# A change to a kernel

A Trainium2 kernel in Tile. Each change is traced through the code before it is run; then its result is given, and at the end why.

## The inputs

The reference program's inputs, by name, type and shape:

~~~text
x: float32 [4, 8, 512, 512]
L0_conv_Wq: float32 [512, 512]
L0_conv_bnq_g: float32 [512]
L0_conv_bnq_b: float32 [512]
L0_conv_bnq_m: float32 [512]
L0_conv_bnq_v: float32 [512]
L0_conv_Wk: float32 [512, 512]
L0_conv_bnk_g: float32 [512]
L0_conv_bnk_b: float32 [512]
L0_conv_bnk_m: float32 [512]
L0_conv_bnk_v: float32 [512]
L0_conv_Wv: float32 [512, 512]
L0_conv_bnv_g: float32 [512]
L0_conv_bnv_b: float32 [512]
L0_conv_bnv_m: float32 [512]
L0_conv_bnv_v: float32 [512]
L0_conv_Wp: float32 [512, 512]
L0_conv_bnp_g: float32 [512]
L0_conv_bnp_b: float32 [512]
L0_conv_bnp_m: float32 [512]
L0_conv_bnp_v: float32 [512]
L0_conv_bias_table: float32 [1023, 8]
L0_conv_gate_scale: float32 [512]
L0_conv_gate_shift: float32 [512]
L1_conv_w: float32 [8, 1, 13, 13]
L2_conv_weight: float32 [8, 8, 3, 3]
L2_conv_bias: float32 [8]
L3_conv_weight: float32 [8, 8, 3, 3]
L3_conv_bias: float32 [8]
~~~

## The kernel

This version passes the check below. Parts that the changes do not touch are left out, as marked.

~~~python
import math
from contextlib import ExitStack
import numpy as np
import concourse.bass as bass
import concourse.tile as tile
from concourse import bass_isa, mybir
from concourse._compat import with_exitstack
from concourse.masks import make_identity
F32 = mybir.dt.float32
BF16 = mybir.dt.bfloat16
F16 = mybir.dt.float16
F32R = mybir.dt.float32r
# ... lines 13 to 15 left out
PSUM = bass.MemoryType.PSUM
P = 128
T, B, N, D, H = 4, 8, 512, 512, 8
DH = D // H
NC = N // P
SQ = 32
G = 4
PAIR = B // G
EPS = 1e-5
MAX_Q = 127.0
ROUND = 12582912.0
K1, R1 = 13, 6
PH, NV = 4, D // 4
W1_IN, W1_OUT = 28, 16
W1_N = N // W1_OUT
X1_R, X1_U = N + 2 * R1, (D + 2 * R1) // PH
SHIFTS = 4
# ... lines 33 to 62 stand in the diff
    slide = np.zeros((K1, PH, W1_IN + W1_OUT - 1, PH), np.float32)
    for d in range(K1):
        slide[d, np.arange(PH), W1_OUT - 1 + d, np.arange(PH)] = 1
    eye = np.zeros((P // PH, PH, SHIFTS, W1_OUT, PH), np.float32)
# ... lines 67 to 79 stand in the diff
    x_in = i["x"]
    x1d = [[tc.dram_tile([X1_R, PH * X1_U], F32, name=f"x1_{t}_{b}") for b in range(B)] for t in range(T)]
    x2d = [tc.dram_tile([N * B, D], F32, name=f"x2_{t}") for t in range(T)]
    const = ctx.enter_context(tc.tile_pool(name="const", bufs=1))
    small = ctx.enter_context(tc.tile_pool(name="small", bufs=2))
    n_c = i["c128"].shape[1] - SHIFTS * M1
    c128 = const.tile([P, n_c], F32, name="c128")
    nc.gpsimd.dma_start(c128, i["c128"][:, :n_c])
    at = 0
    def part(n):
# ... lines 90 to 97 stand in the diff
    avg = const.tile([P, P], F32, name="avg")
    nc.vector.memset(avg, 1.0 / n_half)
    avg_quarter = const.tile([P, P], F32, name="avg_quarter")
    nc.vector.memset(avg_quarter, 0.5 / n_half)
    avg_same = const.tile([P, P], F32, name="avg_same")
    neg_half = const.tile([P, 4 * G], F32, name="neg_half")
    nc.vector.memset(neg_half, -0.5)
    def group_steps(stats, n_groups, n, mask, weights, psum, name, n_each=D // 2, bufs=2):
        mean, m2 = stats[:, :, :, 1], stats[:, :, :, 2]
        gs = [P, n_groups]
        buf = small.tile([P, n_groups, n], F32, tag="gbuf", name=f"gbuf_{name}")
        part_sum = small.tile(gs, F32, tag="gsum", name=f"gsum_{name}")
        m = small.tile(gs, F32, tag=f"gmean_{bufs}", name=f"gmean_{name}", bufs=bufs)
        r = small.tile(gs, F32, tag=f"grstd_{bufs}", name=f"grstd_{name}", bufs=bufs)
        masks = mask.unsqueeze(1).to_broadcast([P, n_groups, n]) if mask is not None else None
        def over_partitions(src):
            nc.vector.tensor_reduce(part_sum, src, AX.X, ALU.add)
            yield
            ps = psum.tile(gs, F32, tag="misc", name=f"gps_{name}")
            nc.tensor.matmul(ps, lhsT=weights, rhs=part_sum, start=True, stop=True)
            yield
            return ps
        if mask is None:
            nc.vector.tensor_copy(m, (yield from over_partitions(mean)))
        else:
            nc.vector.tensor_mul(buf, mean, masks)
            nc.vector.tensor_copy(m, (yield from over_partitions(buf)))
        nc.vector.tensor_sub(buf, mean, m.unsqueeze(2).to_broadcast([P, n_groups, n]))
        nc.vector.tensor_mul(buf, buf, buf)
        nc.vector.scalar_tensor_tensor(
            buf, m2, 1.0 / n_each, buf, op0=ALU.mult, op1=ALU.add
        )
        if mask is not None:
            nc.vector.tensor_mul(buf, buf, masks)
        nc.vector.tensor_scalar_add(r, (yield from over_partitions(buf)), EPS)
        nc.gpsimd.tensor_tensor(r, r, neg_half[:, :n_groups], op=ALU.pow)
        return m, r
    def group_stats(*args, **kwargs):
        steps = group_steps(*args, **kwargs)
        while True:
            try:
                next(steps)
            except StopIteration as end:
# ... lines 141 to 147 stand in the diff
        m, r = group_stats(
            st1[g].rearrange("p t b c k (h z) -> p t (b c k h) z", z=3), T, PAIR * NC * 4, None,
            avg_quarter, psum, f"x1_{g}", n_each=D // 4,
        )
        nc.vector.tensor_copy(r1[:, g, :], r)
# ... lines 153 to 158 stand in the diff
        )
    nc.vector.tensor_scalar_mul(avg_same, same, 1.0 / n_half)
# ... lines 161 to 177 stand in the diff
        layer1.group(0)
        for g in range(1, G):
            if g == 1:
                with ExitStack() as behind:
# ... lines 182 to 194 stand in the diff
):
    nc = tc.nc
    half_scale = 0.5 / math.sqrt(D)
    ps_mm = s.enter_context(tc.tile_pool(name="ps_mm", bufs=4, space=PSUM))
    ps_b = s.enter_context(tc.tile_pool(name="ps_b", bufs=2, space=PSUM))
    ps_1 = s.enter_context(tc.tile_pool(name="ps_1", bufs=1, space=PSUM))
    wpool = s.enter_context(tc.tile_pool(name="w0", bufs=1))
    n_x1 = W1_N * X1_U
    wv = shared.tile([P, NC * D], F32, tag="v", name="w_v")
    wkq = shared.tile([P, max(2 * NC * D, n_x1)], F32, tag="kq", name="w_kq")
    wT = {
        n: w.rearrange("p (c d) -> p c d", c=NC)
        for n, w in (("v", wv), ("k", wkq[:, : NC * D]), ("q", wkq[:, NC * D : 2 * NC * D]))
    }
    eye = shared.tile([K1_P, SHIFTS, M1], F32, name="eye")
    c_twice = {n: wpool.tile([P, D], F32, name=f"c2_{n}") for n in "vkp"}
    toep = [wpool.tile([P, H, NC * P + N - P], BF16, name=f"toep_{j}") for j in range(3)]
    wpT = [wpool.tile([P, NC, D], F32R, name=f"wp_{j}") for j in range(2)]
    cols = wpool.tile([P, len(COLS), NC], F32, name="cols")
    a_half = wpool.tile([P, 4, NC], F32, name="a_half")
    c_half = wpool.tile([P, 4, NC], F32, name="c_half")
    xp = s.enter_context(tc.tile_pool(name="x0", bufs=6))
    xqp = s.enter_context(tc.tile_pool(name="xq0", bufs=1))
    small0 = s.enter_context(tc.tile_pool(name="s0", bufs=4))
    x1p = s.enter_context(tc.tile_pool(name="x1p", bufs=2))
    state = s.enter_context(tc.tile_pool(name="state", bufs=1))
    work = s.enter_context(tc.tile_pool(name="work", bufs=1))
    def load_weights(n, engine):
        rows = i[f"wT_{n}"].rearrange("(q c a) e -> q a c e", c=NC, a=SQ)
        for q in range(P // SQ):
            engine.dma_start(wT[n][q * SQ : (q + 1) * SQ], rows[q])
    nc.scalar.dma_start(cols.rearrange("p a b -> p (a b)"), i["cols"])
    bn = cols[:, :16, :].rearrange("p (n s) c -> p n s c", s=4)
    def batch_norms():
        neg_half = wpool.tile([P, 4, NC], F32, name="nh0")
# ... lines 230 to 235 left out
        nc.vector.scalar_tensor_tensor(
            c, bn[:, :3, 2, :], -1.0, a_half[:, :3, :], op0=ALU.mult, op1=ALU.mult
        )
        op = nc.vector.scalar_tensor_tensor(
            c, bn[:, :3, 1, :], 0.5, c, op0=ALU.mult, op1=ALU.add
        )
        return op.ins
    def as_rows_of(cols):
        n = cols.shape[1]
        ps = ps_mm.tile([n, P], F32, tag="mm", name="ps_rows")
        nc.tensor.transpose(ps, cols, ident)
        rows = wpool.tile([4 * NC, P], F32, tag="rows", name="rows", bufs=2)
        nc.scalar.copy(rows[:n], ps)
        return rows[:n]
    def along_free(rows, j):
        n = rows.shape[0]
        ps = ps_mm.tile([P, D], F32, tag="mm", name="ps_free")
        for c in range(NC):
            at = NC * j + c
# ... lines 255 to 261 left out
    def prepare_in(n):
        j = "qkvp".index(n)
        scale = along_free(a_rows, j)
# ... lines 265 to 268 left out
    def split_bias():
        n_e = n_h // 3
        parts = tc.dram_tile([3, H * n_h], BF16, name="bias_parts")
        src = state.tile([3 * H, n_e], F32, tag="h_o", name="bias_table")
        nc.scalar.dma_start(src, bass.AP(i["table"].tensor, 0, [[n_e, 3 * H], [1, n_e]]))
        part = state.tile([3 * H, 3, n_e], BF16, tag="h_p", name="bias_part")
# ... lines 275 to 299 left out
    def prepare_out(wp32):
        gate_scale, gate_shift = cols[:, 16, :], cols[:, 17, :]
        shift = ps_1.tile([P, NC], F32, tag="misc", name="shift")
# ... lines 303 to 315 left out
        scale = work.tile([P, D], F32, tag="v", name="scale_p", bufs=3)
# ... lines 317 to 329 left out
    def load_x(b, t, name):
        got = []
        for c in range(NC):
            xt = xp.tile([P, D], F32, tag="x", name=f"{name}_{b}_{t}_{c}")
# ... lines 334 to 336 left out
    def load_quarters(b, t):
        xt = xqp.tile([P, N // SQ, P], F32, tag="xq", name=f"xq_{b}_{t}")
        rows = x_in[t, b].rearrange("(j s) (q f) -> q s j f", s=SQ, f=P)
# ... lines 340 to 342 left out
    def as_rows(xt):
        flat = xt.rearrange("p j f -> p (j f)")
# ... lines 345 to 372 left out
    def potential(ps, n, c, t):
        before = c_twice[n] if t == 0 else h_of[n][:, c, :]
# ... lines 375 to 395 left out
    def project_in(n, c, xn, got, t):
        ps = ps_mm.tile([P, D], F32, tag="mm", name="ps_in")
        cut = slice(c * P, (c + 1) * P)
        for k in range(NC):
            lhsT, rhs = (wT["q"][:, k, cut], xn[k]) if n == "q" else (xn[k][:, cut], wT[n][:, k, :])
            mm = nc.tensor.matmul(ps, lhsT=lhsT, rhs=rhs, start=k == 0, stop=k == NC - 1)
# ... lines 402 to 410 left out
        kv = ps_1.tile([P, NC, P], F32, tag="misc", name="ps_kv")
# ... lines 412 to 452 left out
    def project_out(so, c, xt, b, t):
        dst = x1d[t][b]
        last = D + 2 * R1 - 1
        ps = ps_mm.tile([P, D], F32, tag="mm", name="ps_out")
# ... lines 457 to 464 left out
        by_phase = xt.rearrange("p (v g) -> p g v", g=PH)
# ... lines 466 to 483 left out
        flat = x1.rearrange("p f u -> p (f u)")
        at = R1 + c * P
# ... lines 486 to 493 left out
    last = len(steps) - 1
    norms, xs, xns = {}, {}, {}
    potentials = []
    def statistics(g, t, pair, xt):
        key = g, t
# ... lines 499 to 503 left out
    def transpose(n, k):
        if n <= last:
            b, t = steps[n]
            if k == 0:
                m, r = norms[b // PAIR, t]
                flat = xs[n].rearrange("p j f -> p (j f)")
# ... lines 510 to 513 left out
    def load(n):
        if n <= last:
            xs[n] = load_quarters(*steps[n])
# ... lines 517 to 521 left out
    def start_layer1():
        band = shared.tile([K1_P, W1_OUT, B, SHIFTS, PH], F32, tag="v", name="band1")
# ... lines 524 to 542 left out
    first = []
    h_of = {n: state.tile([P, NC, N], F32, tag=f"h_{n}", name=f"h_{n}") for n in "vkq"}
    for n in range(-1, last + 1):
# ... lines 546 to 564 left out
        for a, name in enumerate("vkq"):
            for c in range(NC):
                if n + 1 <= last:
                    did = project_in(name, c, xns[n + 1], spikes, steps[n + 1][1])
# ... lines 569 to 595 left out
def bands1(tc, i, band1d, w_sum, eye, psum, state):
    nc = tc.nc
    n_s = SHIFTS * PH
    n_w, n_p = K1 + 2 * (PH - 1), K1 * PH
    scratch = state.tile([P, 2 * P + B * n_w + PH * n_p + B], F32, tag="h_p", name="bands1")
    at = 0
    def part(n_part, n):
        nonlocal at
        at += n
        return scratch[:n_part, at - n : at]
    zeros, band = part(K1_P, P), part(n_p, P)
    w1 = part(K1, B * n_w).rearrange("k (c d) -> k c d", c=B)
    c13 = part(K1, PH * n_p).rearrange("k (f j) -> k f j", f=PH)
    rows = part(K1, B)
# ... lines 610 to 613 left out
    taps = w1[:, :, PH - 1 : PH - 1 + K1]
# ... lines 615 to 621 left out
    ps = psum.tile([n_p, P], F32, tag="mm", name="ps_band")
# ... lines 623 to 629 left out
    row = W1_OUT * P
# ... lines 631 to 636 left out
    ps = psum.tile([P, B], F32, tag="mm", name="ps_sum")
    nc.tensor.matmul(ps, lhsT=zeros[:K1, :], rhs=rows, start=True, stop=True)
    nc.vector.tensor_copy(w_sum, ps)
def load_image(nc, xt, src):
    row, n_half = PH * X1_U, W1_N // 2
# ... lines 642 to 649 left out
def image_bands(nc, bt, band, b, r, eye):
    for z in range(SHIFTS):
        split = [x.rearrange("p (r o) -> p r o", o=PH) for x in (bt[:, z, :], eye[:, z, :])]
# ... lines 653 to 655 left out
class Layer1:
    def __init__(
        self, s, tc, x1d, x2d, avg, group_steps, r1, mr1, st2, m2, r2, most, w_sum, head, ps_1, pool
    ):
        nc = tc.nc
        self.__dict__.update(
            nc=nc, x1d=x1d, x2d=x2d, avg=avg, group_steps=group_steps, r1=r1, mr1=mr1, st2=st2, m2=m2,
            r2=r2, most=most, ps_1=ps_1, w_sum=w_sum,
# ... lines 664 to 670 left out
    def image(self, g, b, t, off):
# ... lines 672 to 674 left out
        if (b, t) == (0, 0):
            xt, bt = self.head
        else:
            xt = self.xp.tile([K1_P, W1_N, X1_U], F32, tag="x", name=f"x1_{b}_{t}")
# ... lines 679 to 682 left out
        for a in range(n_half // N_PS1):
            ps = self.ps_c.tile([P, N_PS1 * NV], F32, tag="conv", name="ps_conv1")
            for z in range(SHIFTS):
                for q in range(2):
                    w0 = q * n_half + a * N_PS1
                    mm = nc.tensor.matmul(
# ... lines 689 to 695 left out
            at = b % PAIR
            nc.vector.bn_stats(self.st2[:, t, b, a, :], xo[:, a, :])
            for end, op in ((hi, ALU.max), (lo, ALU.min)):
                args = end[:, t, at, a : a + 1], xo[:, a, :], AX.X, op
                if (b, t, a) == (B - 1, T - 1, n_half // N_PS1 - 1):
                    self.last_ends.append(args)
                else:
                    op = nc.vector.tensor_reduce(*args)
        if (b, t) == (0, 0):
            self.started = mm.ins, op.ins
        dst = self.x2d[t]
        for q in range(2):
            for f in range(PH):
                engine = nc.gpsimd if f % 2 else nc.scalar
                engine.dma_start(
                    bass.AP(
                        dst.tensor, dst.offset + (q * n_half * W1_OUT * B + b) * D + f * NV,
                        [[B * D, W1_OUT], [W1_OUT * B * D, n_half], [1, NV]],
                    ),
                    xo[q * M1 + f : (q + 1) * M1 : PH, :, :].rearrange("p a (w v) -> p (a w) v", v=NV),
                )
    def group(self, g):
        nc = self.nc
        n_a = W1_N // 2 // N_PS1
        self.ends[g] = [
            self.bp.tile([P, T, PAIR, n_a], F32, tag=name, name=f"{name}_{g}") for name in ("hi", "lo")
        ]
        for b in range(g * PAIR, (g + 1) * PAIR):
            off = self.bp.tile([P, T], F32, tag="off", name=f"off_{b}")
            nc.vector.tensor_scalar(
                off, self.mr1[:, g, :], self.w_sum[:, b : b + 1], -1.0, op0=ALU.mult, op1=ALU.mult
            )
            for t in range(T):
                self.image(g, b, t, off)
                if g > 0 and b % PAIR == 0 and t == 0:
                    self.next_norm(g - 1)
    def next_norm(self, g):
        nc = self.nc
        n_a = W1_N // 2 // N_PS1
        steps = self.group_steps(
            self.st2[:, :, g * PAIR : (g + 1) * PAIR].rearrange(
                "p t b k (h z) -> p t (b k h) z", z=3
            ),
            T, PAIR * n_a * 2, None, self.avg, self.ps_1, f"x2_{g}",
        )
        while True:
            try:
                next(steps)
                if g == G - 1 and self.last_ends:
                    nc.vector.tensor_reduce(*self.last_ends.pop(0))
                next(steps)
            except StopIteration as end:
                m, r = end.value
                break
        nc.vector.tensor_copy(self.m2[:, :, g], m)
        nc.vector.tensor_copy(self.r2[:, :, g], r)
        every = [P, T, PAIR * n_a]
        hi, lo = (x.rearrange("p t b a -> p t (b a)") for x in self.ends.pop(g))
        nc.vector.tensor_sub(hi, hi, m.unsqueeze(2).to_broadcast(every))
        nc.vector.tensor_sub(lo, m.unsqueeze(2).to_broadcast(every), lo)
# ... lines 756 to 809 stand in the diff
    nc.vector.tensor_reduce(sw, wall, AX.X, ALU.max, apply_absolute_value=True)
    nc.vector.reciprocal(sw, sw)
    nc.vector.tensor_scalar_mul(sw, sw, MAX_Q)
# ... lines 813 to 859 stand in the diff
    ps_2 = s.enter_context(pool("ps_q", 3, space=PSUM))
    ps_3 = s.enter_context(pool("ps_r", 4, space=PSUM))
    wpool = s.enter_context(pool("w2", 2))
    one = wpool.tile([P, 1], F32, name="most_1")
    nc.vector.tensor_reduce(one, most, AX.X, ALU.max)
    ps = ps_1.tile([1, P], F32, tag="misc", name="ps_most")
    nc.tensor.transpose(ps, one, ident)
    top = wpool.tile([1, 1], F32, name="top")
    nc.vector.tensor_reduce(top, ps, AX.X, ALU.max)
    nc.vector.reciprocal(top, top)
    nc.vector.tensor_scalar_mul(top, top, MAX_Q)
    ones = wpool.tile([1, P], F32, name="ones_1")
    nc.vector.memset(ones, 1.0)
    ps = ps_1.tile([P, 1], F32, tag="misc", name="ps_top")
    nc.tensor.matmul(ps, lhsT=ones, rhs=top, start=True, stop=True)
    sx = wpool.tile([P, 1], F32, name="sx")
    nc.vector.tensor_copy(sx, ps)
    nc.vector.tensor_mul(w["inv"], sx, w["sw"])
    nc.vector.reciprocal(w["inv"], w["inv"])
    for mine, src in ((w["m"], m2), (w["r"], r2)):
        own = wpool.tile([P, T, G], F32, tag="own", name="own")
        nc.vector.tensor_mul(own, src, ind.unsqueeze(1).to_broadcast([P, T, G]))
        nc.vector.tensor_reduce(mine, own, AX.X, ALU.add)
    nc.vector.tensor_scalar_mul(w["r"], w["r"], sx)
# ... lines 884 to 988 stand in the diff
        ks = slice(ks.start, ks.stop, ks.step)
        total, squares = (w["sums"][t % 2][:, j, ks] for j in range(2))
        nc.vector.tensor_scalar_mul(total, total, 1.0 / D)
        for h in range(2):
            nc.vector.tensor_copy(st3[:, ks, 3 * h + 1], total)
        nc.vector.tensor_scalar(total, total, w["m"][:, t : t + 1], None, op0=ALU.subtract)
        nc.vector.tensor_mul(total, total, total)
        nc.vector.scalar_tensor_tensor(
            total, total, -1.0 * D, squares, op0=ALU.mult, op1=ALU.add
        )
        for h in range(2):
            nc.vector.tensor_scalar_mul(st3[:, ks, 3 * h + 2], total, 0.5)
# ... lines 1001 to 1096 stand in the diff
    a = {k: np.asarray(v) for k, v in inputs.items()}
    c128, c13, c24 = shape_constants()
    taps = (2, 1, 3, 0)
    arrays = {
        "x": a["x"],
        **{f"wT_{n}": a[f"L0_conv_W{n}"].T for n in "qkvp"},
        "cols": np.stack([a[n] for n in COLS]).reshape(len(COLS), NC, P).transpose(2, 0, 1).reshape(P, -1),
        "table": a["L0_conv_bias_table"].T,
        "w1": a["L1_conv_w"][:, 0].transpose(1, 0, 2).reshape(K1, B * K1),
        "w2": a["L2_conv_weight"].transpose(taps).reshape(3 * B, 3 * B),
        "w3": a["L3_conv_weight"].transpose(taps).reshape(3 * B, 3 * B),
        "b2": np.tile(a["L2_conv_bias"], W2_ROWS)[:, None],
        "b3": np.tile(a["L3_conv_bias"], W2_ROWS)[:, None],
        "c128": c128,
        "c13": c13,
        "c24": c24,
    }
    arrays = {k: np.ascontiguousarray(v) for k, v in arrays.items()}
    nc = bacc.Bacc("TRN2", target_bir_lowering=False, num_devices=1)
    aps = {
        k: nc.dram_tensor(f"in_{k}", v.shape, F32, kind="ExternalInput").ap()
        for k, v in arrays.items()
    }
    out = nc.dram_tensor("out_0", (T, B, N, D), F32, kind="ExternalOutput").ap()
    with tile.TileContext(nc) as tc:
        network(tc, aps, out)
    got = run_bass_kernel_spmd(nc, [{f"in_{k}": v for k, v in arrays.items()}], core_ids=[0])
    return got.results[0]["out_0"]
~~~

## The check

Each version is built for the chip and then run in the instruction-level simulator with its race detector on. The run must end, and the outputs must be finite and agree with the reference within bounds. A version can fail by a data race, a semaphore race, a deadlock, NaN or inf, wrong values, a read of memory that it has not written, or a refusal by the build. The simulator fills memory that was never written with NaN and refuses most reads of bytes that still belong to an earlier tile. Tile gives a tile its slot at its first write; tiles of one tag take their slots in the order in which the code first writes them, while other ready work may be reordered; a deadlock over slots is found when the kernel is built. The race detector takes semaphore waits and drains, with what follows from them, as order. Queue order serves between TensorE's matmuls and transposes, except in the row-tile case below; on another engine it does not order a compute instruction's write after an earlier compute instruction's read, whatever the distance. It also counts as data races, when nothing orders them, two engines on one PSUM bank and 32-partition quadrant, reads included; two matmuls from different row tiles of one tiling mode into one bank and quadrant; and two Pool instructions in which different Q7 cores both read or both write the same 16 partitions, the cores being counted from each operand's start partition. A wait on an engine's compute instruction covers its earlier compute instructions. Most reads of SBUF or PSUM bytes last written under another tensor's name are refused, padding included.

## Change 1, to the kernel above

~~~diff
--- before.py
+++ after.py
@@ -33,30 +33,18 @@
 K1_P, M1 = W1_IN * PH, W1_OUT * PH
 N_PS1 = 4
 W2_ROWS = 16
-W_IN, W_STEP, W_ALL = 8, 6, 85
-N_PAIRS = (W_ALL + 3) // 4
-W2_N = 2 * N_PAIRS - 1
-HALF = P // 2
+OCT, QUAD = 8, 4
+HALF, QP = P // 2, P // 4
+W2_N = N // W2_ROWS
+N_PREP = W2_N // 2 + 1
+N_3 = W2_N // 2 + 1
 LAG = 3
-RING = 23 + LAG
-def place(q):
-    p, c = divmod(q, 4)
-    return p, c // 2, (c % 2) ^ (c // 2)
-def windows(k):
-    p, j = divmod(k, 2)
-    every = [(a, 4 * p + 2 * j + (a ^ j)) for a in range(2)]
-    return [(a, q) for a, q in every if q < W_ALL]
-def valid(q):
-    return 0 if q == 0 else 1, W_IN if q == W_ALL - 1 else W_IN - 1
+RING = W2_N + 2 * LAG + 5
 BN = [f"L0_conv_bn{n}_{s}" for n in "qkvp" for s in "gbmv"]
 COLS = BN + ["L0_conv_gate_scale", "L0_conv_gate_shift"]
 def shape_constants():
     p = np.arange(P)
     block = (p[:, None] // DH == p[None, :] // DH).astype(np.float32)
-    mask2 = np.zeros((2, W_IN, B, W2_N, 2), np.float32)
-    for k in range(W2_N):
-        for a, q in windows(k):
-            mask2[a, slice(*valid(q)), :, k] = 1
     group = p % B // PAIR
     ind = (group[:, None] == np.arange(G)).astype(np.float32)
     same = (group[:, None] == group[None, :]).astype(np.float32)
@@ -67,13 +55,19 @@
     for o in range(W1_OUT):
         for f in range(PH):
             eye[o + R1, (f + R1) % PH, (f + R1) // PH, o, f] = 1
-    c128 = np.concatenate(
-        [block, same, ind, mask2.reshape(P, -1), eye.reshape(P, -1)], 1
-    )
-    c24 = np.zeros((3, B, 2 * W_IN + 1, B), np.float32)
-    for dy in range(3):
-        c24[dy, np.arange(B), W_IN - 1 + dy, np.arange(B)] = 1
-    return c128, slide.reshape(K1, -1), c24.reshape(3 * B, -1)
+    inside = (p // B != OCT - 1).astype(np.float32)[:, None]
+    c128 = np.concatenate([block, same, ind, inside, eye.reshape(P, -1)], 1)
+    def rows(n, first_out, slots):
+        into = np.zeros((3, B, 2, n, n, B), np.float32)
+        for o in range(n):
+            for k in range(2):
+                for i, row in enumerate(slots):
+                    dy = row + k * n - (o + first_out) + 1
+                    if 0 <= dy < 3:
+                        into[dy, np.arange(B), k, o, i, np.arange(B)] = 1
+        return into.reshape(3 * B, -1)
+    c24 = np.concatenate([rows(OCT, 0, [*range(OCT - 1), -1]), rows(QUAD, 1, range(QUAD))], 1)
+    return c128, slide.reshape(K1, -1), c24
 @with_exitstack
 def network(ctx: ExitStack, tc: tile.TileContext, i: dict, out: bass.AP):
     nc = tc.nc
@@ -90,8 +84,7 @@
         nonlocal at
         at += n
         return c128[:, at - n : at]
-    block, same, ind = part(P), part(P), part(G)
-    mask2 = part(W2_N * 2)
+    block, same, ind, inside = part(P), part(P), part(G), part(1)
     ident = const.tile([P, P], F32, name="ident")
     make_identity(nc, ident)
     n_half = PAIR * N * 2
@@ -141,7 +134,6 @@
                 return end.value
     r1 = const.tile([P, G, T], F32, name="r1")
     mr1 = const.tile([P, G, T], F32, name="mr1")
-    st1 = [const.tile([P, T, PAIR, NC, 2, 6], F32, name=f"st1_{g}") for g in range(G)]
     band1d = tc.dram_tile([K1_P, W1_OUT * B * SHIFTS * PH], F32, name="band1d")
     w_sum = const.tile([P, B], F32, name="w_sum")
     def norm1(g, psum):
@@ -153,6 +145,7 @@
         nc.vector.tensor_mul(mr1[:, g, :], m, r)
     first = ctx.enter_context(ExitStack())
     shared = first.enter_context(tc.tile_pool(name="shared", bufs=1))
+    st1 = [shared.tile([P, T, PAIR, NC, 2, 6], F32, name=f"st1_{g}") for g in range(G)]
     with ExitStack() as s:
         head = layer0(
             s, tc, i, x_in, x1d, ident, block, avg, group_stats, st1, norm1, band1d, r1, w_sum, shared
@@ -161,17 +154,19 @@
     def pool(name, bufs=1, **where):
         return tc.tile_pool(name=name, bufs=bufs, reuse_waits="tile", **where)
     late = ctx.enter_context(pool("late", side="right"))
-    st2 = late.tile([P, T, B, W1_N // 2 // N_PS1, 6], F32, name="st2")
     m2 = late.tile([P, T, G], F32, name="m2")
     r2 = late.tile([P, T, G], F32, name="r2")
     most = late.tile([P, G], F32, name="most")
     early = {
-        "x": ctx.enter_context(pool("x2", 9, side="right")),
+        "x": ctx.enter_context(pool("x2", 7, side="right")),
         "y": ctx.enter_context(pool("y2", 2, side="right")),
-        "o": ctx.enter_context(pool("o3", 10, side="right")),
+        "o": ctx.enter_context(pool("o3", 6, side="right")),
     }
     with ExitStack() as s:
         ps_1 = s.enter_context(pool("ps_2", space=PSUM))
+        st2 = s.enter_context(pool("st2")).tile(
+            [P, T, B, W1_N // 2 // N_PS1, 6], F32, name="st2"
+        )
         layer1 = Layer1(
             s, tc, x1d, x2d, avg, group_steps, r1, mr1, st2, m2, r2, most, w_sum, head, ps_1, pool
         )
@@ -182,13 +177,13 @@
                     for op in layer1.started:
                         behind.enter_context(tc.issue_after(op))
                     norm1(G - 1, ps_1)
-                    w23 = weights23(tc, i, late, early["y"], ps_1, ident)
+                    w23 = weights23(tc, i, late, early, ps_1, ident, inside)
             layer1.group(g)
         layer1.next_norm(G - 1)
     first.close()
     with ExitStack() as s:
         layers23(
-            s, tc, x2d, out, ident, ind, mask2, avg_same, group_steps, m2, r2, most, w23, early, pool
+            s, tc, x2d, out, ident, ind, avg_same, group_steps, m2, r2, most, w23, early, pool
         )
 def layer0(
     s, tc, i, x_in, x1d, ident, block, avg, group_stats, st1, norm1, band1d, r1, w_sum, shared
@@ -756,54 +751,52 @@
         nc.vector.tensor_tensor(hi, hi, lo, op=ALU.max)
         nc.vector.tensor_mul(hi, hi, r.unsqueeze(2).to_broadcast(every))
         nc.vector.tensor_reduce(self.most[:, g : g + 1], hi, AX.XY, ALU.max)
-def weights23(tc, i, pool, scratch, ps_1, ident):
+def weights23(tc, i, pool, early, ps_1, ident, inside):
     nc = tc.nc
     def col(name, n=1):
         return pool.tile([P, n], F32, name=name)
     n_taps = 3 * B
+    n2, n3 = 2 * OCT * HALF, 2 * QUAD * QP
     w = {}
-    parts = scratch.tile([P, 2, D], F32, tag="y", name="parts")
-    c24 = parts[:n_taps, 0, : i["c24"].shape[1]]
-    nc.scalar.dma_start(c24, i["c24"])
-    w2, w3, below = (parts[:n_taps, 1, j * n_taps : (j + 1) * n_taps] for j in range(3))
+    into = early["x"].tile([P, 2, D], F32, tag="x", name="into2")
+    into2 = into.rearrange("p n d -> p (n d)")[:n_taps, :n2]
+    nc.scalar.dma_start(into2, i["c24"][:, :n2])
+    parts = early["y"].tile([P, 2, D], F32, tag="y", name="parts")
+    into3 = parts[:n_taps, 0, :n3]
+    nc.scalar.dma_start(into3, i["c24"][:, n2 : n2 + n3])
+    w2, w3 = parts[:n_taps, 1, :n_taps], parts[:n_taps, 1, n_taps : 2 * n_taps + B]
     nc.scalar.dma_start(w2, i["w2"])
-    nc.scalar.dma_start(w3, i["w3"])
-    inner = parts[:, 1, P : P + 3 * HALF // 2].bitcast(BF16)
+    nc.scalar.dma_start(w3[:, :n_taps], i["w3"])
+    nc.vector.tensor_copy(w3[:, n_taps:], ident[:n_taps, B : 2 * B])
     w["b2"], b3 = col("b2"), col("b3")
     nc.scalar.dma_start(w["b2"], i["b2"])
     nc.scalar.dma_start(b3, i["b3"])
     w["b23"] = col("b23")
     nc.vector.tensor_add(w["b23"], w["b2"], b3)
-    def banded(taps, band, name, firsts):
-        for b, first in enumerate(firsts):
-            ps = ps_1.tile([P, W_IN, n_taps], F32, tag="misc", name=f"ps_{name}")
-            for row in range(W_IN):
-                at = (W_IN - first - row) * B
-                for a in range(2):
+    def banded(into, taps, n, band, name):
+        size, n_c = n * B, taps.shape[1]
+        for k in range(2):
+            ps = ps_1.tile([P, n, n_c], F32, tag="misc", name=f"ps_{name}")
+            for o in range(n):
+                at = (k * n + o) * size
+                for g in range(P // size):
                     nc.tensor.matmul(
-                        ps[a * HALF : (a + 1) * HALF, row, :], lhsT=c24[:, at : at + HALF],
+                        ps[g * size : (g + 1) * size, o, :], lhsT=into[:, at : at + size],
                         rhs=taps, start=True, stop=True,
                     )
-            for dx in range(3):
+            for x in range(n_c // B):
                 nc.vector.tensor_copy(
-                    band[:, b, dx, :].rearrange("p (r c) -> p r c", c=B),
-                    ps[:, :, dx * B : (dx + 1) * B],
-                )
-        return band
-    band3 = pool.tile([P, 2, 3, HALF], F32, name="band3")
-    w["band3"] = banded(w3, band3, "band3", (-1, 1))
-    w["sum3"] = pool.tile([P, 2, HALF], F32, name="sum3")
+                    band[:, k, x, :].rearrange("p (o c) -> p o c", c=B),
+                    ps[:, :, x * B : (x + 1) * B],
+                )
+    band3 = pool.tile([P, 2, 4, QP], F32, name="band3")
+    banded(into3, w3, QUAD, band3, "band3")
+    w["band3"] = band3[:, :, :3, :]
+    w["sum3"] = pool.tile([P, 2, QP], F32, name="sum3")
     nc.vector.tensor_add(w["sum3"], band3[:, :, 0, :], band3[:, :, 1, :])
     nc.vector.tensor_add(w["sum3"], w["sum3"], band3[:, :, 2, :])
-    w["eye3"] = pool.tile([P, 2, 3, HALF], F32, name="eye3")
-    nc.vector.memset(w["eye3"], 0.0)
-    nc.vector.tensor_add(
-        w["eye3"][:, 0, 1, B:], ident[:, : HALF - B], ident[:, HALF : P - B]
-    )
-    nc.vector.tensor_add(
-        w["eye3"][:, 1, 1, : HALF - B], ident[:, B:HALF], ident[:, HALF + B :]
-    )
-    wall = scratch.tile([P, 2, D], F32, tag="y", name="wall")
+    w["eye3"] = band3[:, :, 3, :]
+    wall = early["y"].tile([P, 2, D], F32, tag="y", name="wall")
     wall = wall.rearrange("p n d -> p (n d)")[:, : n_taps * n_taps]
     nc.scalar.dma_start(wall, bass.AP(i["w2"].tensor, 0, [[0, P], [1, n_taps * n_taps]]))
     w["sw"] = sw = col("sw")
@@ -813,47 +806,20 @@
     nc.vector.tensor_scalar_mul(w2, w2, sw[:n_taps])
     nc.vector.tensor_scalar(w2, w2, MAX_Q, -MAX_Q, op0=ALU.min, op1=ALU.max)
     nc.vector.tensor_scalar(w2, w2, ROUND, ROUND, op0=ALU.add, op1=ALU.subtract)
-    w["band2"] = band2 = pool.tile([P, 2, 3, P], BF16, name="band2")
-    nc.gpsimd.memset(band2, 0.0)
-    inner = banded(w2, inner.rearrange("p (b x m) -> p b x m", b=1, x=3), "inner2", (0,))
-    nc.vector.tensor_copy(below, w2)
-    nc.vector.memset(below[: 2 * B, :], 0.0)
-    ps = ps_1.tile([P, 2, n_taps], F32, tag="misc", name="ps_outer2")
-    for a in range(2):
-        half = slice(a * HALF, (a + 1) * HALF)
-        at = (W_IN - W_STEP) * B
-        nc.tensor.matmul(
-            ps[half, 0, :], lhsT=c24[:B, at : at + HALF], rhs=w2[:B, :], start=True, stop=True
-        )
-        at = (W_STEP + 1) * B
-        nc.tensor.matmul(
-            ps[half, 1, :], lhsT=c24[:, at : at + HALF], rhs=below, start=True, stop=True
-        )
-    for a in range(2):
-        half = slice(a * HALF, (a + 1) * HALF)
-        nc.vector.tensor_copy(
-            band2[half, :, :, half],
-            inner[half, 0, :, :].unsqueeze(1).to_broadcast([HALF, 2, 3, HALF]),
-        )
-        for j in range(2):
-            at = (1 - a) * HALF + (0 if j == a else HALF - B)
-            nc.vector.tensor_copy(
-                band2[half, j, :, at : at + B],
-                ps[half, 0 if j == a else 1, :].rearrange("p (x c) -> p x c", c=B),
-            )
+    w["band2"] = band2 = pool.tile([P, 3, 3, HALF], BF16, name="band2")
+    banded(into2, w2, OCT, band2, "band2")
+    nc.vector.tensor_scalar_mul(band2[:, 2], band2[:, 0], inside)
     w["xq"] = [pool.tile([P, 2, PH + 2, NV], BF16, name=f"xq_{j}") for j in range(3)]
     for xq in w["xq"]:
         nc.gpsimd.memset(xq, 0.0)
     w["st3"] = [pool.tile([P, W2_N, 6], F32, name=f"st3_{j}") for j in range(2)]
-    for st3 in w["st3"]:
-        nc.gpsimd.memset(st3, 0.0)
     w["sums"] = [pool.tile([P, 2, W2_N], F32, name=f"sums_{j}") for j in range(2)]
     w["inv"] = col("inv")
     w["m"], w["r"] = col("m_own", T), col("r_own", T)
     w["mr"] = col("mr_own", T)
     return w
 def layers23(
-    s, tc, x2d, out, ident, ind, mask2, avg_same, group_steps, m2, r2, most, w, early, pool
+    s, tc, x2d, out, ident, ind, avg_same, group_steps, m2, r2, most, w, early, pool
 ):
     nc = tc.nc
     ps_1 = s.enter_context(pool("ps_3", space=PSUM))
@@ -884,105 +850,135 @@
     nc.vector.scalar_tensor_tensor(
         w["mr"], w["m"], -1.0, w["r"], op0=ALU.mult, op1=ALU.mult
     )
-    x3 = s.enter_context(pool("x3")).tile([P, 2 * RING, D + 2], F32, name="x3")
-    def by_phase(x):
-        return x.rearrange("p (g v) -> p g v", g=PH)
-    def tiles(p):
-        return [k for k in (2 * p, 2 * p + 1) if k < W2_N]
-    def slot(t, p):
-        return 2 * ((t * N_PAIRS + p) % RING)
+    x3 = s.enter_context(pool("x3")).tile([P, RING, PH + 2, NV], F32, name="x3")
+    free, slots, edged = list(range(RING)), {}, set()
     ahead, ready = {}, {}
+    def rows_of(t, row, n, n_p):
+        src = x2d[t]
+        return bass.AP(
+            src.tensor, src.offset + row * B * D, [[D, n_p], [W2_ROWS * B * D, n], [1, D]]
+        )
     def load(t, p):
         ahead[t, p] = xt = early["x"].tile([P, 2, D], F32, tag="x", name=f"x2_{t}_{p}")
-        src = x2d[t]
-        first, second = (dict(windows(k)) for k in (2 * p, 2 * p + 1))
-        for a, q in first.items():
-            n = 2 if a in second else 1
-            step = second[a] - q if n == 2 else 1
+        first = 2 * p * W2_ROWS
+        if p in (0, N_PREP - 1):
+            nc.gpsimd.memset(xt[QP:HALF, 0, :], 0.0)
+        if p == N_PREP - 1:
+            nc.sync.dma_start(xt[HALF - B : HALF, :1, :], rows_of(t, first - 1, 1, B))
+            return
+        for a in range(2):
+            end = (a + 1) * HALF
             nc.sync.dma_start(
-                xt[a * HALF : (a + 1) * HALF, :n, :],
-                bass.AP(
-                    src.tensor, src.offset + q * W_STEP * B * D,
-                    [[D, HALF], [step * W_STEP * B * D, n], [1, D]],
-                ),
+                xt[a * HALF : end - B, :, :], rows_of(t, first + a * OCT, 2, HALF - B)
             )
-    def tiles_apart(t, p, n):
-        return [slice(j, j + 1) for j in range(n)] if (t, p) == (0, 0) else [slice(0, n)]
+            j = 1 if p == 0 and a == 0 else 0
+            nc.sync.dma_start(
+                xt[end - B : end, j:, :],
+                rows_of(t, first + a * OCT - 1 + j * W2_ROWS, 2 - j, B),
+            )
+    def part_of(p):
+        return (slice(QP, HALF), slice(0, 1)) if p == N_PREP - 1 else (slice(0, P), slice(0, 2))
+    def tiles_apart(t, p):
+        tiles = part_of(p)[1]
+        return [slice(j, j + 1) for j in range(2)] if (t, p) == (0, 0) else [tiles]
     def normalise(t, p):
-        n, n_p = len(tiles(p)), HALF * len(windows(tiles(p)[-1]))
-        x = ahead.pop((t, p))[:n_p, :n, :]
+        own = part_of(p)[0]
+        x = ahead.pop((t, p))
         y = early["y"].tile([P, 2, D], F32, tag="y", name="y2")
-        for j in tiles_apart(t, p, n):
+        for j in tiles_apart(t, p):
             op = nc.scalar.activation(
-                y[:n_p, j, :], x[:, j, :], AF.Identity, bias=w["mr"][:n_p, t : t + 1],
-                scale=w["r"][:n_p, t : t + 1],
+                y[own, j, :], x[own, j, :], AF.Identity, bias=w["mr"][own, t : t + 1],
+                scale=w["r"][own, t : t + 1],
             )
-        ready[t, p] = x, y[:n_p, :n, :]
+        if p < N_PREP - 1:
+            for a in range(2):
+                end = (a + 1) * HALF
+                nc.scalar.dma_start(
+                    x[end - B : end, :, :],
+                    rows_of(t, 2 * p * W2_ROWS + (a + 1) * OCT - 1, 2, B),
+                )
+        ready[t, p] = x, y
         return op.ins
     def quantise(t, p):
         x, y = ready[t, p]
-        n_p, n, _ = y.shape
-        xq = w["xq"][(t * N_PAIRS + p) % 3][:n_p, :n]
-        for j in tiles_apart(t, p, n):
+        own, n = part_of(p)
+        xq = w["xq"][(t * N_PREP + p) % 3]
+        if p == N_PREP - 1:
+            nc.gpsimd.memset(xq[:QP, 0], 0.0)
+        for j in tiles_apart(t, p):
             op = nc.vector.tensor_scalar(
-                xq[:, j, 1 : PH + 1, :].rearrange("p n g v -> p n (g v)"), y[:, j, :], ROUND, ROUND,
-                op0=ALU.add, op1=ALU.subtract,
+                xq[own, j, 1 : PH + 1, :].rearrange("p n g v -> p n (g v)"), y[own, j, :], ROUND,
+                ROUND, op0=ALU.add, op1=ALU.subtract,
             )
-        nc.gpsimd.tensor_copy(xq[:, :, 0, 1:], xq[:, :, PH, : NV - 1])
-        nc.gpsimd.tensor_copy(xq[:, :, PH + 1, : NV - 1], xq[:, :, 1, 1:])
+        nc.gpsimd.tensor_copy(xq[own, n, 0, 1:], xq[own, n, PH, : NV - 1])
+        nc.gpsimd.tensor_copy(xq[own, n, PH + 1, : NV - 1], xq[own, n, 1, 1:])
         ready[t, p] = x, xq
         return op.ins
     def by_sums(t):
-        return range(0 if t == 0 else 1, W2_N - 1, 1 if t == 0 else 2)
+        return range(0 if t == 0 else 1, W2_N, 1 if t == 0 else 2)
+    def token(size):
+        ps = ps_1.tile([P, 1], F32, tag="misc", name="token")
+        own = w["band2"][:size, 0, 0, :]
+        return nc.tensor.matmul(
+            ps[:size, :], lhsT=own[:, :size], rhs=own[:, :1], start=True, stop=True
+        ).ins
+    def products2(ps, t, k, dx, last):
+        halves = [slice(a * HALF, (a + 1) * HALF) for a in range(2)]
+        for a, half in enumerate(halves):
+            kind, j, b = 0, k, a
+            if last:
+                kind, j, b = 1, k + a, 1 - a
+            elif k == 0 and a == 0:
+                kind = 2
+            xq = ready[t, j // 2][1]
+            mm = nc.tensor.matmul(
+                ps[half, :], lhsT=w["band2"][halves[b], kind, dx, :],
+                rhs=xq[halves[b], j % 2, dx : dx + PH, :],
+                start=dx == 0 and not last, stop=dx == 2 and last, skip_group_check=True,
+            )
+        return mm
+    open2 = {}
     def layer2(t, p):
-        ks = tiles(p)
-        n_p = HALF * len(windows(ks[-1]))
-        x, xq = ready.pop((t, p))
-        s0 = slot(t, p)
+        for k in (2 * p, 2 * p + 1) if p < N_PREP - 1 else (W2_N,):
+            if k < W2_N:
+                open2[k] = ps_2.tile([P, D], F32, tag="conv2", name="ps_conv2")
+            for dx in range(3):
+                if k < W2_N:
+                    mm = products2(open2[k], t, k, dx, False)
+                if k > 0:
+                    if dx == 0:
+                        token(HALF)
+                    mm = products2(open2[k - 1], t, k - 1, dx, True)
+            token(HALF)
+            if k > 0:
+                evict2(t, k - 1, open2.pop(k - 1))
+        if p > 0:
+            del ready[t, p - 1]
+        if p == N_PREP - 1:
+            del ready[t, p]
+        return mm.ins
+    def evict2(t, k, ps):
+        x = ready[t, k // 2][0][:, k % 2, :]
+        slots[t, k] = free.pop(0)
+        own = x3[:, slots[t, k], :, :]
         st3 = w["st3"][t % 2]
-        for j, k in enumerate(ks):
-            ps = ps_2.tile([P, D], F32, tag="conv2", name="ps_conv2")
-            for dx in range(3):
-                mm = nc.tensor.matmul(
-                    ps[:n_p, :], lhsT=w["band2"][:n_p, j, dx, :n_p],
-                    rhs=xq[:, j, dx : dx + PH, :], start=dx == 0, stop=dx == 2,
-                )
-            own = x3[:n_p, s0 + j, 1 : D + 1]
-            sums = w["sums"][t % 2][:, :, k : k + 1]
-            summed = k in by_sums(t)
-            done["DVE"] = nc.vector.scalar_tensor_tensor(
-                own.rearrange("p (v g) -> p g v", g=PH), by_phase(ps[:n_p, :]), w["inv"][:n_p],
-                by_phase(x[:, j, :]), op0=ALU.mult, op1=ALU.add,
-                accum_out=sums[:, 0, :] if summed else None,
+        inner = own[:, 1 : PH + 1, :].rearrange("p g v -> p (g v)")
+        sums = w["sums"][t % 2][:, :, k : k + 1]
+        summed = k in by_sums(t)
+        done["DVE"] = nc.vector.scalar_tensor_tensor(
+            inner, ps, w["inv"], x, op0=ALU.mult, op1=ALU.add,
+            accum_out=sums[:, 0, :] if summed else None,
+        ).ins
+        if summed:
+            square = wpool.tile([P, D], BF16, tag="square", name="square")
+            done["ACT"] = nc.scalar.activation(
+                square, inner, AF.Square, bias=w["m"][:, t : t + 1], scale=-1.0,
+                accum_out=sums[:, 1, :],
             ).ins
-            if summed:
-                square = wpool.tile([P, D], BF16, tag="square", name="square")
-                done["ACT"] = nc.scalar.activation(
-                    square, own, AF.Square, bias=w["m"][:, t : t + 1], scale=-1.0,
-                    accum_out=sums[:, 1, :],
-                ).ins
-            else:
-                done["DVE"] = nc.vector.bn_stats(st3[:n_p, k, :], own).ins
-        return mm.ins
-    pairs = x3[:, :, 1 : D + 1].rearrange("p (n j) d -> p n j d", j=2)
-    def halos(t, p0, p1):
-        for c in (0, 2):
-            first = max(p0, 1) if c == 0 else p0
-            n = min(p1, (W_ALL - c + 3) // 4) - first
-            _, j, a = place(c)
-            before, j_b, a_b = place(c + 3)
-            for q0, q1, n_q in split(t, first, n, before - 1):
-                here = pairs[a * HALF : (a + 1) * HALF, q0 : q0 + n_q, j, :]
-                there = pairs[a_b * HALF : (a_b + 1) * HALF, q1 : q1 + n_q, j_b, :]
-                end = (W_IN - 1) * B
-                yield here[:B], there[W_STEP * B : (W_STEP + 1) * B]
-                yield there[end : end + B], here[B : 2 * B]
-    def split(t, p, n, back):
-        while n > 0:
-            q0, q1 = slot(t, p) // 2, slot(t, p + back) // 2
-            now = min(n, RING - q0, RING - q1)
-            yield q0, q1, now
-            n, p = n - now, p + now
+        else:
+            done["DVE"] = nc.vector.bn_stats(st3[:, k, :], inner).ins
+        nc.gpsimd.tensor_copy(own[:, 0, 1:], own[:, PH, : NV - 1])
+        nc.gpsimd.tensor_copy(own[:, PH + 1, : NV - 1], own[:, 1, 1:])
     def norm3(t):
         st3 = w["st3"][t % 2]
         ks = by_sums(t)
@@ -1001,96 +997,143 @@
         st3 = st3.rearrange("p k (h z) -> p (k h) z", z=3)
         nc.vector.tensor_scalar_add(st3[:, :, 1], st3[:, :, 1], w["b2"])
         m, r = yield from group_steps(
-            st3.unsqueeze(1), 1, W2_N * 2, mask2, avg_same, ps_1, f"x3_{t}"
+            st3.unsqueeze(1), 1, W2_N * 2, None, avg_same, ps_1, f"x3_{t}"
         )
         zero = wpool.tile([P, 1], F32, tag="zero", name="zero")
         nc.vector.tensor_sub(zero, m, w["b2"])
-        band = wpool.tile([P, 2, 3, HALF], F32, tag="band", name="band_t")
-        nc.vector.scalar_tensor_tensor(
-            band, w["band3"], r, w["eye3"], op0=ALU.mult, op1=ALU.add
-        )
+        band = wpool.tile([P, 2, 3, QP], F32, tag="band", name="band_t")
+        nc.vector.tensor_scalar_mul(band, w["band3"], r)
+        nc.vector.tensor_add(band[:, :, 1, :], band[:, :, 1, :], w["eye3"])
         scaled = wpool.tile([P, 1], F32, tag="scaled", name="scaled")
         nc.vector.tensor_mul(scaled, zero, r)
         yield
+        pad = wpool.tile([P, PH + 2, NV], F32, tag="pad", name="pad")
+        nc.gpsimd.tensor_copy(
+            pad.rearrange("p g v -> p (g v)"), zero.to_broadcast([P, (PH + 2) * NV])
+        )
         ps = ps_1.tile([P, 1], F32, tag="misc", name="ps_const")
-        for a in range(2):
-            half = slice(a * HALF, (a + 1) * HALF)
-            nc.tensor.matmul(
-                ps[half, :], lhsT=w["sum3"][half, a, :], rhs=scaled[half, :], start=True, stop=True
-            )
+        for g in range(P // QP):
+            own = slice(g * QP, (g + 1) * QP)
+            for k in range(2):
+                nc.tensor.matmul(
+                    ps[own, :], lhsT=w["sum3"][own, k, :], rhs=scaled[own, :],
+                    start=k == 0, stop=k == 1,
+                )
         const = wpool.tile([P, 1], F32, tag="const", name="const")
         nc.vector.tensor_sub(const, w["b23"], ps)
-        norms[t] = zero, band, const
+        norms[t] = zero, band, const, pad
         yield
-    def layer3(t, p, zero, band, const):
-        ks = tiles(p)
-        s0 = slot(t, p)
-        n_p = HALF * len(windows(ks[-1]))
-        edge = x3[:n_p, s0 : s0 + len(ks), 0 : D + 2 : D + 1]
-        nc.gpsimd.tensor_copy(edge, zero[:n_p].unsqueeze(2).to_broadcast([n_p, len(ks), 2]))
-        ps = [ps_3.tile([P, D], F32, tag="conv3", name="ps_conv3") for _ in ks]
+    def banks3(i):
+        got, first_low = [], QUAD * (N_3 - 2) + 2
+        if i < N_3 - 1:
+            first = QUAD * (i - 1) + 2
+            got.append([(q, c) for c, q in enumerate(range(first, first + QUAD)) if q >= -1])
+        k = N_3 - 2 + i
+        got.append([(QUAD * k + c, c) for c in range(QUAD) if QUAD * k + c >= first_low])
+        return got
+    def quad_of(t, q):
+        k, g = divmod(q, QUAD)
+        if 0 <= k < W2_N:
+            return x3[g * QP : (g + 1) * QP, slots[t, k]], g
+        return norms[t][3][g * QP : (g + 1) * QP], g
+    def edge(t, i):
+        zero = norms[t][0]
+        for quads in banks3(i):
+            for q, _ in quads:
+                for k in (q // QUAD, (q + 1) // QUAD):
+                    if 0 <= k < W2_N and (t, k) not in edged:
+                        edged.add((t, k))
+                        flat = x3[:, slots[t, k]].rearrange("p g v -> p (g v)")
+                        n = (PH + 2) * NV
+                        nc.gpsimd.tensor_copy(flat[:, 0 : n : n - 1], zero.to_broadcast([P, 2]))
+    def products3(banks, n, dx, last):
+        t, i = divmod(n, N_3)
+        band = norms[t][1]
+        for ps, quads in zip(banks, banks3(i)):
+            for q, c in quads:
+                src, g = quad_of(t, q + last)
+                mm = nc.tensor.matmul(
+                    ps[c * QP : (c + 1) * QP, :],
+                    lhsT=band[g * QP : (g + 1) * QP, int(last), dx, :],
+                    rhs=src[:, dx : dx + PH, :],
+                    start=dx == 0 and not last, stop=dx == 2 and last, skip_group_check=True,
+                )
+        return mm
+    open3 = {}
+    def layer3(n):
+        t, i = divmod(n, N_3)
+        if n < T * N_3:
+            if i == 0:
+                edge(t, 0)
+            if i + 1 < N_3:
+                edge(t, i + 1)
+            open3[n] = [
+                ps_3.tile([P, D], F32, tag="conv3", name="ps_conv3") for _ in banks3(i)
+            ]
         for dx in range(3):
-            for j, k in enumerate(ks):
-                for a, q in windows(k):
-                    half = slice(a * HALF, (a + 1) * HALF)
-                    b = 1 if q == W_ALL - 1 else a ^ j
-                    mm = nc.tensor.matmul(
-                        ps[j][b * HALF : (b + 1) * HALF, :], lhsT=band[half, b, dx, :],
-                        rhs=x3[half, s0 + j, dx : dx + D],
-                        start=dx == 0, stop=dx == 2,
-                    )
-        for j, k in enumerate(ks):
-            q = 4 * p + 2 * j
-            used = slice(HALF if q == W_ALL - 1 else 0, P)
+            if n < T * N_3:
+                mm = products3(open3[n], n, dx, False)
+            if n > 0:
+                if dx == 0:
+                    token(QP)
+                mm = products3(open3[n - 1], n - 1, dx, True)
+        token(QP)
+        if n > 0:
+            evict3(*divmod(n - 1, N_3), open3.pop(n - 1))
+        return mm.ins
+    def evict3(t, i, banks):
+        const = norms[t][2]
+        for ps, quads in zip(banks, banks3(i)):
             o = early["o"].tile([P, D], F32, tag="o", name="o3")
-            nc.scalar.activation(o[used], ps[j][used], AF.Identity, bias=const[used])
-            row, n = q * W_STEP + 1, 2 * W_STEP
-            at = 2 * B
-            if q == 0:
-                row, n, at = row - 1, n + 1, at - B
-            if q == W_ALL - 1:
-                n, at = W_STEP + 1, HALF
+            begin = quads[0][1] * QP
+            cuts = [(0, P)] if begin == 0 else [(begin, HALF), (HALF, P)] if begin < HALF else [(HALF, P)]
+            for a, b in cuts:
+                nc.scalar.activation(
+                    o[a:b].rearrange("p (v g) -> p v g", g=PH),
+                    ps[a:b].rearrange("p (g v) -> p v g", g=PH), AF.Identity, bias=const[a:b],
+                )
+            row = QUAD * quads[0][0] + 1
+            first = max(row, 0)
+            n = min(QUAD * quads[-1][0] + 1 + QUAD, N) - first
+            at = begin + (first - row) * B
             nc.sync.dma_start(
-                out[t, :, row : row + n, :].rearrange("c r w -> r c w"), o[at : at + n * B, :]
+                out[t, :, first : first + n, :].rearrange("c r w -> r c w"), o[at : at + n * B, :]
             )
-        return mm.ins
-    n_chunk = N_PAIRS // 2
-    copies, at_once = [], 0
-    n_all = T * N_PAIRS
+        middle = N_3 - 2
+        done_with = [middle + i] if i > 0 else []
+        if 0 < i <= middle:
+            done_with.append(i - 1)
+        if i == middle:
+            done_with.append(middle)
+        free.extend(slots.pop((t, k)) for k in done_with)
+    n_all = T * N_PREP
     norms, norm, done, behind = {}, iter(()), {}, ()
-    for n in range(n_all + N_PAIRS + LAG):
-        if n < n_all:
-            for m in range(6) if n == 0 else [n + 5]:
-                if m < n_all:
-                    load(*divmod(m, N_PAIRS))
-            with ExitStack() as order:
-                for op in done.values():
-                    order.enter_context(tc.issue_after(op))
-                for m in range(3) if n == 0 else [n + 2]:
+    with tc.manual_schedule(engines={mybir.EngineType.PE}):
+        for n in range(n_all + N_3 + LAG + 1):
+            if n < n_all:
+                for m in range(6) if n == 0 else [n + 5]:
                     if m < n_all:
-                        first = normalise(*divmod(m, N_PAIRS))
-                for m in range(2) if n == 0 else [n + 1]:
-                    if m < n_all:
-                        then = quantise(*divmod(m, N_PAIRS))
-            with ExitStack() as order:
-                for op in (first, then, *behind):
-                    order.enter_context(tc.issue_after(op))
-                did = layer2(*divmod(n, N_PAIRS))
-        next(norm, None)
-        if n_chunk < n <= n_all + 3 and n % n_chunk == 3:
-            t, p = divmod(n - 3 - n_chunk, N_PAIRS)
-            copies = list(halos(t, p, p + n_chunk))
-            at_once = -(-len(copies) // (n_chunk - 2))
-        for _ in range(min(at_once, len(copies))):
-            engine = nc.sync if n < N_PAIRS else nc.gpsimd
-            engine.dma_start(*copies.pop(0))
-        if n >= N_PAIRS + LAG:
-            t, p = divmod(n - N_PAIRS - LAG, N_PAIRS)
-            with tc.issue_after(did):
-                behind = (layer3(t, p, *norms[t]),)
-        if n < n_all and n % N_PAIRS == N_PAIRS - 1:
-            norm = norm3(n // N_PAIRS)
-        next(norm, None)
+                        load(*divmod(m, N_PREP))
+                with ExitStack() as order:
+                    for op in done.values():
+                        order.enter_context(tc.issue_after(op))
+                    for m in range(3) if n == 0 else [n + 2]:
+                        if m < n_all:
+                            first = normalise(*divmod(m, N_PREP))
+                    for m in range(2) if n == 0 else [n + 1]:
+                        if m < n_all:
+                            then = quantise(*divmod(m, N_PREP))
+                with ExitStack() as order:
+                    for op in (first, then, *behind):
+                        order.enter_context(tc.issue_after(op))
+                    did = layer2(*divmod(n, N_PREP))
+            next(norm, None)
+            if n >= N_3 + LAG:
+                with tc.issue_after(did):
+                    behind = (layer3(n - N_3 - LAG),)
+            if n < n_all and n % N_PREP == N_PREP - 1:
+                norm = norm3(n // N_PREP)
+            next(norm, None)
 def kernel(**inputs):
     import concourse.bacc as bacc
     from concourse.bass_utils import run_bass_kernel_spmd
~~~

### Trace

1. Hunks in order.
- Constants: W2_N = 32, N_PREP = N_3 = 17, RING = 32 + 6 + 5 = 43.
- c128 loses `mask2` and gains `inside`; c24 holds two tables.
- `st1` moves into `shared`, `st2` into a pool of its own; x goes 9 to 7 buffers, o goes 10 to 6.
- weights23: `into2` in tag x, `into3`, w2, w3 in tag y, `banded`, band2 [P,3,3,64], band3 [P,2,4,32]; the st3 memset goes.
- layers23: x3 [P,43,6,128], new load, normalise, quantise, `token` in PSUM tag misc, `products2`, `evict2`.
- norm3 gains `pad`. Layer 3 is rebuilt over quads, with `banks3`, `edge`, `free`, and PE under `manual_schedule`. Halo DMAs go.

2. Tables. c24 is 2·8·8·8 = 1024 wide, then 2·4·4·8 = 256; `n2` = 1024 and `n3` = 256 agree, and `into2` exactly fills a [2,512] tile. In `rows(OCT, ...)` slots 0..6 are rows 0..6 and slot 7 is row -1. Output 7 needs rows 6, 7, 8: row 6 from k=0, row 7 from the next octet's slot 7, row 8 from its slot 0. Complete. For QUAD, outputs are rows 1..4; output 4 takes row 3 from k=0 and rows 4, 5 from k=1. `w3[:, n_taps:]` copies `ident[:24, 8:16]`, the dy=1 identity, so `band3[:, :, 3, :]` is the residual. It is written before `banded` reads it. Each banded PSUM tile (192 or 128 words) fits a bank.

3. SBUF, in bytes per partition in layers23. const: about 3328. small: about 1216 from printed users. late: 14112 (xq 9216, st3 1536, band2 1152, band3 1024, and the rest). early: 28672 + 8192 + 12288 = 49152. x3: 43·768·4 = 132096. w2: 11264, with pad 6144, square 2048, band 1536. The sum is 211168, against 208 KiB = 212992 in the Trainium skill's SBUF page. Unseen users of `small` have about 1,600 bytes left. It fits on the printed lines. In PSUM, 1 + 3 + 4 = 8 banks.

4. Loads. (0,0): a=0 fills partitions 0..55 with rows 0..6 and 16..22; `xt[56:64, 1:]` gets row 15; [56:64, 0] is zero from the memset of 32..63. a=1 gets rows 8..14 and 24..30, slot 7 rows 7 and 23. p=16 takes only row 511, at partitions 56..63. normalise there reads 32..63 alone, all written. Rows at 32..55 become mr rather than 0: does that reach the sum? For kind 1, only slots 0 and 7 have nonzero weight, and slot 0 is cleared by `memset(xq[:QP, 0], 0.0)`. Harmless. Row -1 at the top is killed by `inside` through kind 2.

5. Residual rows. The output's slot 7 is row 7, whereas x's slot 7 was row -1. The DMA after the activation replaces it with `2 * p * W2_ROWS + (a + 1) * OCT - 1`, both tiles, a tracked write after read. x of tile p-1 lives until layer2(p), so tiles n-1..n+5 are live: seven, as allotted. xq needs n-1, n, n+1: three.

6. PSUM between row tiles. First products of k run row half a into out half a; the last ones run row half 1-a into out half a of the same bank. The Trainium skill's PSUM page says different row tiles may not access one bank at once. Is there a wait? Per k: first dx=0 of k, `token(HALF)`, last of k-1. The token's misc slot has one buffer, so its write needs the previous token's tile released. That previous token stands after all first products of k-1, and a wait on it covers them. Where norm3's gps sits between, the token waits for the DVE copy, which waited for PE. Whether the builder turns the PE-only release into a semaphore wait is not printed; if it leaves queue order, this is a race on every k. The token's placement behind fresh dx=0 work fits a real wait. This stays open as the main risk.

7. Written bits. `start=dx == 0 and not last` clears each half's own quadrants once; later products add. In layer 3 each column tile c is one quadrant with its own start. Columns not in `quads` are not evicted: i=0 begins at 32 and 64.

8. Does misc deadlock? gps is written before a yield, then layer3's tokens follow in PE order, then the DVE copy in code order. The copy needs only the gps matmul, and DVE is not manually ordered, so it can be placed ahead of evictions that need the token. No cycle. norm3 yields six times from n=16 to n=19; layer3 starts at n=20 with `norms[0]` set. The last call, n=88, is layer3(68), last products only.

9. Ring. After n=16, 32 slots; n=17: 33; 18: 35; 19: 37; 20: 39; 21: 41; 22: 43, then layer3(2) evicts i=1 and frees tiles 16 and 0. Later 43, 41 again. Around the crossing, i=15 frees 30, 14, 15 and i=16 frees 31; after that 41, then 43. `free.pop(0)` never meets an empty list. All 32 tiles are freed.

10. Quads. First banks cover -1..61, second banks 62..127. Out-of-range quads -1 and 128 use `pad`. `edge` writes flat elements 0 and 767; the halo copies write the rest. Output i=0: row -3, first 0, n = 9, at = 56, so 72 partitions end at 128. The last bank: 15 rows from 497. Four ps_3 banks serve two calls of two.

11. Statistics without the memset: group_steps reads fields 1 and 2 of each half; bn_stats or norm3 writes both for every k, on all partitions. Count: 32·2·32 = 2048 = n_half.

12. Pool. `memset(xt[QP:HALF, 0, :])` and the p=16 copies start at partition 32, so cores 0 and 1 serve 32..63, while x3 halo copies starting at 0 use cores 2 and 3 there. Do they meet on the same bytes? xq's slot is next written at tile n+3, whose Pool copies wait on DVE, which waits on PE's reads of the earlier copy. xt's later writers are DMAs or a memset with the same start. Same bytes are ordered. If the rule is applied to partitions alone, the memset at n=11 has no wait on the previous halo copies unless the builder adds one; that is not settled here.

13. Weighing. Indices, ring, values and space close. The riskiest new accesses are the crossed row tiles into one bank, closed by the `token` chain on the single misc buffer, and after that the Pool operands starting at 32. Either would fail as a data race. The forecast is a pass, with a race as the alternative.

Verdict before the run: it passes the check (chance of passing: 58 in 100).

### Result

The version passed the check. It also gave the right result on a Trainium2 chip.

## Why change 1 passed

A near version failed with a data race:

~~~text
PsumBankConflict: PSUM bank conflict (core 0): PE WRITE(ps_conv2_16797) and the earlier PE WRITE(ps_conv2_16797) both use PSUM bank 1, partitions 0-31, and nothing orders them: the earlier instruction is PE instruction #11436 and engine PE is only synchronized with PE instructions through #11426. PSUM collision: two Tensor Engine matmuls from different row tiles (stationary operands at SBUF partitions 0 and 64, tiling mode 64x64) write the same PSUM bank quadrant (partitions 0-63 and 0-63) without ordering. The PE array runs different row tiles of one tiling mode concurrently; on trn2 this is NRT error 1004 (PSUM_COLLISION) at 4 or more fp32 columns per matmul and silently wrong sums at 1-2  [cut]
~~~

From that version to this one (the hunks that bear on the fault; 5 others are left out):

~~~diff
--- before.py
+++ after.py
@@ -917,15 +917,12 @@
     def by_sums(t):
         return range(0 if t == 0 else 1, W2_N, 1 if t == 0 else 2)
-    open2, own_rows = {}, {}
-    def finish(mm, key):
-        if key in own_rows:
-            tc.add_manual_dep(
-                mm.ins, own_rows.pop(key).name,
-                mybir.DependencyInfo(mybir.DependencyClass.Sync, mybir.DependencyReason.DATA),
-                reason="rows",
-            )
-    def products2(t, k, dx, last):
+    def token(size):
+        ps = ps_1.tile([P, 1], F32, tag="misc", name="token")
+        own = w["band2"][:size, 0, 0, :]
+        return nc.tensor.matmul(
+            ps[:size, :], lhsT=own[:, :size], rhs=own[:, :1], start=True, stop=True
+        ).ins
+    def products2(ps, t, k, dx, last):
         halves = [slice(a * HALF, (a + 1) * HALF) for a in range(2)]
-        ps = open2[k]
         for a, half in enumerate(halves):
             kind, j, b = 0, k, a
@@ -940,9 +937,6 @@
                 start=dx == 0 and not last, stop=dx == 2 and last, skip_group_check=True,
             )
-            if last:
-                finish(mm, (2, t, k))
-        if not last and dx == 2:
-            own_rows[2, t, k] = mm.ins
-        return mm.ins
+        return mm
+    open2 = {}
     def layer2(t, p):
         for k in (2 * p, 2 * p + 1) if p < N_PREP - 1 else (W2_N,):
@@ -951,7 +945,10 @@
             for dx in range(3):
                 if k < W2_N:
-                    mm = products2(t, k, dx, False)
+                    mm = products2(open2[k], t, k, dx, False)
                 if k > 0:
-                    mm = products2(t, k - 1, dx, True)
+                    if dx == 0:
+                        token(HALF)
+                    mm = products2(open2[k - 1], t, k - 1, dx, True)
+            token(HALF)
             if k > 0:
                 evict2(t, k - 1, open2.pop(k - 1))
@@ -1050,10 +1047,9 @@
                         n = (PH + 2) * NV
                         nc.gpsimd.tensor_copy(flat[:, 0 : n : n - 1], zero.to_broadcast([P, 2]))
-    open3 = {}
-    def products3(n, dx, last):
+    def products3(banks, n, dx, last):
         t, i = divmod(n, N_3)
         band = norms[t][1]
-        for ps, bank in zip(open3[n], banks3(i)):
-            for q, c in bank:
+        for ps, quads in zip(banks, banks3(i)):
+            for q, c in quads:
                 src, g = quad_of(t, q + last)
                 mm = nc.tensor.matmul(
@@ -1063,9 +1059,6 @@
                     start=dx == 0 and not last, stop=dx == 2 and last, skip_group_check=True,
                 )
-                if last:
-                    finish(mm, (3, n))
-        if not last and dx == 2:
-            own_rows[3, n] = mm.ins
-        return mm.ins
+        return mm
+    open3 = {}
     def layer3(n):
         t, i = divmod(n, N_3)
@@ -1080,15 +1073,18 @@
         for dx in range(3):
             if n < T * N_3:
-                mm = products3(n, dx, False)
+                mm = products3(open3[n], n, dx, False)
             if n > 0:
-                mm = products3(n - 1, dx, True)
+                if dx == 0:
+                    token(QP)
+                mm = products3(open3[n - 1], n - 1, dx, True)
+        token(QP)
         if n > 0:
             evict3(*divmod(n - 1, N_3), open3.pop(n - 1))
-        return mm
+        return mm.ins
     def evict3(t, i, banks):
         const = norms[t][2]
-        for ps, bank in zip(banks, banks3(i)):
+        for ps, quads in zip(banks, banks3(i)):
             o = early["o"].tile([P, D], F32, tag="o", name="o3")
-            begin = bank[0][1] * QP
+            begin = quads[0][1] * QP
             cuts = [(0, P)] if begin == 0 else [(begin, HALF), (HALF, P)] if begin < HALF else [(HALF, P)]
             for a, b in cuts:
~~~

The easiest place to break is one conv2 bank. `products2` with `last` false sends row half 0 to output half 0, and with `last` true it sends row half 1 (`b = 1 - a`) there. The PSUM page leaves ordering different row tiles in one bank to software, and the message gives the rule: the PE array runs different row tiles of one tiling mode concurrently.

What keeps it right is `token`. Its "misc" tile has one buffer, so a token needs the previous one's slot. The token closing a trip follows every first product of k. The next trip's `token(HALF)` stands before the crossed products of k, and a wait on the closing token covers them. `manual_schedule` for PE holds that order.

The near version had only `add_manual_dep` on the first crossed matmul in place of the tokens; whether it also held PE in manual order is not printed. It failed on that pair: stationary partitions 0 and 64, both writing 0-63 of one bank, with PE synchronized only through #11426 and the earlier write #11436. So the dependency gave no wait that covers this pair; the message does not say why. `products3` has the same pattern, and its tokens do the same; the printed part of the message names only `ps_conv2`.

The trace in hindsight. Step 6 decided it: it named the crossed row tiles and the token chain, but left open whether the release on the same engine becomes a real wait. That rests on builder behaviour not printed. The pass settles it for this build in the simulator, and the near version's message confirms the hazard. The space sum of 211168, the ring peak of 43, the six yields and the output of 72 partitions all recount correctly. Step 3 rested partly on unseen users of `small`, and the build closes that. Step 12's doubt about Pool cores is closed for the checker only; the correct run on the chip shows no harm there but does not prove an order.

To carry over. When matmuls from two row tiles of one tiling mode accumulate into one PSUM bank and quadrant, find the wait or drain between the last write of one row tile and the first of the other, and check that the PE order keeps it in place.
